# A change to a kernel

A Trainium2 kernel in raw Bass. Each change is traced through the code before it is run; then its result is given, and at the end why.

## The inputs

The reference program's inputs, by name, type and shape:

~~~text
x: float32 [8, 64, 512]
ctx_1024: float32 [8, 1601, 512]
L0_xattn_Wq: float32 [512, 512]
L0_xattn_bq: float32 [512]
L0_xattn_Wk: float32 [512, 512]
L0_xattn_bk: float32 [512]
L0_xattn_Wv: float32 [512, 512]
L0_xattn_bv: float32 [512]
L0_attn_Wq: float32 [512, 512]
L0_attn_Wk: float32 [512, 512]
L0_attn_Wv: float32 [512, 512]
L0_attn_gq: float32 [32]
L0_attn_gk: float32 [32]
L0_attn_Wo: float32 [512, 512]
L0_attn_bo: float32 [512]
L0_attn_ln_w: float32 [512]
L0_attn_ln_b: float32 [512]
L0_ffn_gate_w: float32 [8, 512]
L0_ffn_w_gate: float32 [8, 256, 512]
L0_ffn_w_up: float32 [8, 256, 512]
L0_ffn_w_down: float32 [8, 512, 256]
~~~

## The kernel

This version passes the check below. Parts that the changes do not touch are left out, as marked.

~~~python
from contextlib import ExitStack
import concourse.bass as bass
from concourse import mybir
B, S, D = 8, 64, 512
KEYS = 1601
P = 128
DC = D // P
PAIRS = B // 2
FULL = KEYS // P
TAIL = KEYS - FULL * P
KT = FULL + 1
GT = 2
GROUPS = -(-KT // GT)
CHUNKS = [(0, 4), (4, 8), (8, FULL), (FULL, KT)]
NCH = len(CHUNKS)
HEADS, HD = 16, 32
HPC = P // HD
THRESH, SHARP = 0.29514, 15.0
EPS = 1e-5
NORM_EPS = 1e-12
E, I = 8, 256
IC = I // P
SLOTS = P
EROWS = 512
MAXR = -(-EROWS // SLOTS)
# ... lines 26 to 37 stand in the diff
LINKS = {"sum": 1, "y": 2, "q": 1, "k": 1, "o": 2, "route": 5, "rank": 2}
LINK_AT = {}
ATT_LINKS = 0
for _step in STEPS:
    LINK_AT[_step] = ATT_LINKS
    ATT_LINKS += LINKS.get(_step, 0)
LINK_AT["end"] = ATT_LINKS
SOFT_LINKS = NCH + 2
COUNT_LINKS = 3
ROUND_LINKS = 3 + E
def program(nc, A):
    f32, f16, i32 = mybir.dt.float32, mybir.dt.float16, mybir.dt.int32
    ALU, ACT, AX = mybir.AluOpType, mybir.ActivationFunctionType, mybir.AxisListType
    scale = float(D) ** -0.5
    ctx = ExitStack()
    with ctx:
        def sb(name, shape, dt=f32):
            return ctx.enter_context(nc.sbuf_tensor(name + "_sb", shape, dt))
# ... lines 56 to 59 left out
        CT = sb("CT", [P, 2 * 2 * DC * GT * P])
# ... lines 61 to 71 left out
        WV = sb("WV", [P, DC * D])
        wv = WV[:, :].rearrange("p (c n) -> p c n", c=DC)
        AW = sb("AW", [P, 3 * DC * D])
        awq, awk, awv = (AW[:, i * DC * D:(i + 1) * DC * D].rearrange("p (c n) -> p c n", c=DC) for i in range(3))
        AO = sb("AO", [P, DC * D])
        awo = AO[:, :].rearrange("p (c n) -> p c n", c=DC)
        WQK = sb("WQK", [P, 2 * DC * D])
        wq = WQK[:, 0:DC * D].rearrange("p (c n) -> p c n", c=DC)
        wkT = WQK[:, DC * D:2 * DC * D].rearrange("p (c n) -> p c n", c=DC)
        qmask = WQK[:, 0:DC * HPC * P].rearrange("p (c j n) -> p c j n", c=DC, j=HPC)
# ... lines 82 to 93 left out
        wdn = [d.rearrange("p (c n) -> p c n", c=IC) for _, d in places]
        got = [(AW if e < 6 else AO)[0:SLOTS, (e % 6) * 2 * D:(e % 6 + 1) * 2 * D] for e in range(E)]
# ... lines 96 to 109 stand in the diff
        rowv = sb("rowv", [P, ROWV])
        bv, bo = rowv[:, 0:D], rowv[:, D:2 * D]
        ident = sb("ident", [P, P])
        before = sb("before", [P, P], f16)
        ones16 = sb("ones16", [P, P], f16)
# ... lines 115 to 117 left out
        halves = sb("halves", [P, 3])
        nhalf = sb("nhalf", [P, 2 * HEADS])
# ... lines 120 to 123 left out
        st = sb("st", [P, PAIRS, 6])
        mv = sb("mv", [P, PAIRS, 2])
        ratio = sb("ratio", [P, 1])
        rstd = sb("rstd", [P, PAIRS])
        ss = sb("ss", [P, 2 * HEADS])
        rn = sb("rn", [P, 2 * HEADS])
        gates = sb("gates", [P, 2 * HEADS])
        sm = sb("sm", [P, 8])
        rt = sb("rt", [P, 2, E])
        onehot = sb("onehot", [P, E], f16)
        onesum = sb("onesum", [P, E], f16)
        slot = sb("slot", [P, PAIRS])
        cnt = sb("cnt", [P, 16])
# ... lines 137 to 140 left out
        idxg = sb("idxg", [SLOTS, E], i32)
        idxs = sb("idxs", [SLOTS, E], i32)
        def bank(name, n=1):
            return ctx.enter_context(nc.psum_tensor(name, [P, n * 512], f32))
# ... lines 145 to 153 stand in the diff
        down_bank = [SC[:, 0:D], SC[:, D:2 * D]]
        scratch = nc.dram_tensor("rows", (B * S, 2 * D), f32, kind="Internal").ap()
        names = """passed x_in0 x_in1 wq_in wkT_in vec_in rowv_in wv_in aq_in ak_in av_in awo_in gwT_in
            half_made part_made const_made bias_made ln0_eps ln0_pow xn_made xnT_turned xnT_act xnT_dve
            qp_made qp_moved qk_made qk_moved c_made c_moved gmul gred masks_zeroed
            qcur_made turned0 turned1 moved0 moved1 scored shift_made exp_made pv_chunk rsum_made on_made on_turned pvt_made
            x_loaded xbv_made y_made x1_made x1b_made var1 pow1
            a2_made ratio_made a2_turned rawT_made normT_made v_made v_moved q_made q_sq ssq powq qh_made
            k_made k_sq ssk powk k_moved graw_made gates_made vp_made q_turned qmask_act qmask_dve
            k_turned kT_made al_made scaled_made res_made resbd_made col_made cg_made cg_turned cgT_made
            o_made x2_made var3 pow3 h_made h_turned hT_made lg_made top_made en_made hot_made
            xr_made xr_free rank_made sum_hot slot_made iota_made count_made rounds_made
            pick_made tok_made idx_made x_turned xT_moved gu_made gate_made act_made y2_made yout_made
            pro_chain soft_chain att_chain round_chain""".split()
# ... lines 168 to 173 left out
        def earlier(eng, name, n):
            if not isinstance(n, int) or n > 0:
                eng.wait_ge(s[name], n)
        def earlier_last(eng, name, n):
            if isinstance(n, int) and n > 0:
                eng.wait_ge(s[name], n)
        def settle(eng):
            eng.sem_inc(s["passed"], 1)
        def turned_bank(bank):
            return bank[:, :].rearrange("p (c n) -> p c n", c=DC)
# ... lines 184 to 196 left out
        def _(sp):
# ... lines 198 to 210 left out
            def load_weight(dst, name, signal):
                sp.dma_start(dst, A[name].rearrange("(c p) n -> p c n", p=P)).then_inc(s[signal], 16)
            def load_expert(e):
                sp.dma_start(wgu[e], A["wgu"][e]).then_inc(s_w[e], 16)
                sp.dma_start(wdn[e], A["wdn"][e]).then_inc(s_w[e], 16)
            def load_x(p):
                earlier(sp, "x1_made", p)
# ... lines 218 to 224 stand in the diff
            load_weight(wq, "wq", "wq_in")
            load_weight(wkT, "wkT", "wkT_in")
# ... lines 227 to 229 left out
            sp.wait_ge(s["qk_made"], DC)
            sp.wait_ge(s["c_made"], 1)
# ... lines 232 to 238 left out
            with sp.Fori(1, PAIRS - 1) as p:
                load_x(p)
# ... lines 241 to 247 stand in the diff
            sp.wait_ge(s["y_made"], PAIRS)
# ... lines 249 to 254 stand in the diff
        def _(pool):
            g = nc.gpsimd
            g.memset(nhalf[:], -0.5).then_inc(s["half_made"], 1)
# ... lines 258 to 280 left out
            def pair_inputs(p):
                pool.wait_ge(s["qk_moved"], DC)
                pool.wait_ge(s["c_moved"], 1)
                earlier(pool, "scored", GROUPS * p)
                earlier(pool, "shift_made", p)
                g.tensor_copy(qcur[:], qk[:, :, bass.ds(p * P, P)]).then_inc(s["qcur_made"], 1)
                g.tensor_copy(ccur[:], call[:, bass.ds(p, 1)]).then_inc(s["qcur_made"], 1)
# ... lines 288 to 311 stand in the diff
            pool.wait_ge(s["ak_in"], 16)
            for n in range(2 * DC):
                w = (awq, awk)[n // DC][:, n % DC, :].rearrange("p (h d) -> p h d", h=HEADS)
                at = 2 * D + HD * (n // DC)
                gv = rowv[:, at:at + HD].unsqueeze(1).to_broadcast([P, HEADS, HD])
                if n >= 2:
                    pool.wait_ge(s["gred"], n - 1)
# ... lines 319 to 332 stand in the diff
            with pool.Fori(0, nr) as r:
                pool.wait_ge(s["idx_made"], 2 * r + 2)
                settle(pool)
                for e in range(E):
                    g.indirect_dma_start(out=got[e], out_offset=None, in_=scratch[:, :],
                                         in_offset=bass.IndirectOffsetOnAxis(ap=idxg[:, e:e + 1], axis=0)).then_inc(s_got[e], 16)
# ... lines 339 to 348 left out
        def _(act):
# ... lines 350 to 361 left out
            a.copy(call[:], ST[:, 0:PAIRS]).then_inc(s["c_moved"], 1)
            def exponentials(p):
                act.wait_ge(s["shift_made"], p + 1)
                earlier(act, "pv_chunk", NCH * p)
                for c, (lo, hi) in enumerate(CHUNKS):
                    keys = slice(lo * P, min(hi * P, KEYS))
# ... lines 368 to 387 stand in the diff
                elif step == "k":
                    act.wait_ge(s["k_made"], p + 1)
                    act.wait_ge(s["ssq"], p + 1)
                    a.activation(sq[:], A0[:, :], ACT.Square).then_inc(s["k_sq"], 1)
# ... lines 392 to 398 stand in the diff
                        q = slice(HD * j, HD * (j + 1))
                        a.copy(qmask[q, :, j, :], turned_bank(A1)[q, :, :]).then_inc(s["qmask_act"], 1)
                elif step in ("align0", "align1"):
                    half = int(step[-1])
                    act.wait_ge(s["scaled_made"], 2 * p + half + 1)
                    a.activation(res[:, 2 * half:2 * half + 2, :], res[:, 2 * half:2 * half + 2, :], ACT.Tanh,
# ... lines 405 to 414 stand in the diff
            act.wait_ge(s["bias_made"], 1)
            for t in range(KT):
                move_keys(act, a.copy, 0, 0, t)
# ... lines 418 to 443 stand in the diff
                for e in range(E):
                    act.wait_ge(s["gu_made"], E * r + e + 1)
                    if e:
                        act.wait_ge(s["act_made"], E * r + e)
                    a.activation(gate_t[:], gate_up(e)[:, 0:IC, :], ACT.Tanh, scale=0.5).then_inc(s["gate_made"], 1)
        @block.vector
        def _(dve):
            v = nc.vector
            def linker(name, base):
                n = [0]
                def step(ins, settled=False):
                    n[0] += 1
                    ins.then_inc(s[name], 1)
                    dve.wait_ge(s[name], base + n[0])
                    if settled:
                        settle(dve)
                return step, n
            link, _ = linker("pro_chain", 0)
# ... lines 462 to 475 left out
            def maximum(p, c):
                link, _ = linker("soft_chain", SOFT_LINKS * p + c)
                dve.wait_ge(s["scored"], GROUPS * p + min(CHUNKS[c][1] // GT, GROUPS - 1) + (c == NCH - 1))
                link(v.tensor_reduce(mx[:, c:c + 1], chunk_scores[c], AX.X, ALU.max))
            def shift(p):
                maximum(p, NCH - 1)
                link, n = linker("soft_chain", SOFT_LINKS * p + NCH)
                link(v.tensor_reduce(mx[:, NCH:NCH + 1], mx[:, 0:NCH], AX.X, ALU.max))
                dve.wait_ge(s["qcur_made"], 2 * p + 2)
                link(v.tensor_tensor(mx[:, NCH + 1:NCH + 2], mx[:, NCH:NCH + 1], ccur[:], ALU.add))
                v.tensor_scalar(mx[:, NCH + 2:NCH + 3], mx[:, NCH + 1:NCH + 2], ccur[:, 0:1], -scale, ALU.subtract, ALU.mult).then_inc(s["shift_made"], 1)
# ... lines 487 to 498 stand in the diff
                    link(v.tensor_reduce(esum[:, NCH:NCH + 1], esum[:, 0:NCH], AX.X, ALU.add))
                    v.reciprocal(esum[:, NCH + 1:NCH + 2], esum[:, NCH:NCH + 1]).then_inc(s["rsum_made"], 1)
# ... lines 501 to 516 stand in the diff
                                        ALU.mult, ALU.add).then_inc(s["normT_made"], 1)
                elif step == "q":
                    dve.wait_ge(s["q_sq"], p + 1)
                    link(v.tensor_reduce(ss[:, 0:HEADS], heads(sq), AX.X, ALU.add))
                    v.tensor_scalar(ss[:, 0:HEADS], ss[:, 0:HEADS], NORM_EPS ** 2, None, ALU.max).then_inc(s["ssq"], 1)
                elif step == "k":
                    dve.wait_ge(s["powq"], p + 1)
                    v.tensor_tensor(heads(qh), heads(A1), rn[:, 0:HEADS].unsqueeze(2).to_broadcast([P, HEADS, HD]), ALU.mult).then_inc(s["qh_made"], 1)
                    dve.wait_ge(s["k_sq"], p + 1)
                    link(v.tensor_reduce(ss[:, HEADS:], heads(sq), AX.X, ALU.add))
                    v.tensor_scalar(ss[:, HEADS:], ss[:, HEADS:], NORM_EPS ** 2, None, ALU.max).then_inc(s["ssk"], 1)
                elif step == "turn":
                    dve.wait_ge(s["masks_zeroed"], 1)
                    dve.wait_ge(s["q_turned"], p + 1)
                    for j in range(2, HPC):
                        q = slice(HD * j, HD * (j + 1))
                        v.tensor_copy(qmask[q, :, j, :], turned_bank(A1)[q, :, :]).then_inc(s["qmask_dve"], 1)
                    dve.wait_ge(s["powk"], p + 1)
                    dve.wait_ge(s["graw_made"], p + 1)
                    v.tensor_tensor(gates[:], ST[:, 0:2 * HEADS], rn[:], ALU.mult).then_inc(s["gates_made"], 1)
                elif step in ("align0", "align1"):
                    half = int(step[-1])
# ... lines 539 to 545 stand in the diff
                        for h in range(2):
                            dve.wait_ge(s["res_made"], 2 * p + h + 1)
                            for k in range(2):
                                q = slice(S * k, S * (k + 1))
                                v.tensor_scalar(resbd[q, hs * h:hs * (h + 1), q],
                                                res[q, 2 * h:2 * h + 2, :].rearrange("p c (j t) -> p (c j) t", t=S),
                                                1.0, 0.5, ALU.add, ALU.mult).then_inc(s["resbd_made"], 1)
                elif step == "col":
                    dve.wait_ge(s["col_made"], p + 1)
                    v.tensor_tensor(heads(cg), heads(A0), gates[:, 0:HEADS].unsqueeze(2).to_broadcast([P, HEADS, HD]), ALU.mult).then_inc(s["cg_made"], 1)
# ... lines 556 to 569 stand in the diff
                    dve.wait_ge(s["top_made"], p + 1)
                    link(v.tensor_scalar(rt[:, 0, :], A0[:, 0:E], sm[:, 0:1], None, ALU.is_equal))
                    link(v.tensor_tensor(rt[:, 0, :], rt[:, 0, :], desc[:], ALU.mult))
                    link(v.tensor_reduce(sm[:, 1:2], rt[:, 0, :], AX.X, ALU.max))
                    v.tensor_scalar(onehot[:], rt[:, 0, :], sm[:, 1:2], None, ALU.is_equal).then_inc(s["hot_made"], 1)
# ... lines 575 to 578 left out
                    v.tensor_scalar(XR[:, 0:D], XR[:, 0:D], sm[:, 3:4], None, ALU.mult).then_inc(s["xr_made"], 1)
                elif step == "rank":
                    dve.wait_ge(s["rank_made"], p + 1)
                    link(v.tensor_tensor(rt[:, 1, :], A1[:, 0:E], ebase[:], ALU.add))
                    link(v.tensor_tensor(rt[:, 1, :], rt[:, 1, :], onehot[:], ALU.mult))
# ... lines 584 to 589 stand in the diff
            dve.wait_ge(s["vec_in"], 16)
            for t in range(GT):
# ... lines 592 to 599 left out
            for n in range(2 * DC):
                dve.wait_ge(s["gmul"], n + 1)
# ... lines 602 to 639 stand in the diff
            assert n[0] == COUNT_LINKS
            dve.wait_ge(s["rounds_made"], 1)
            nr = dve.value_load(rounds[0:1, 0:1], min_val=1, max_val=MAXR)
            with dve.Fori(0, nr) as r:
                link, n = linker("round_chain", COUNT_LINKS + ROUND_LINKS * r)
# ... lines 645 to 678 left out
        def _(pe):
# ... lines 680 to 685 left out
            def project(bank, left, right):
                for c in range(DC):
                    last = t_.matmul(bank[:, :], left[:, c, :], right[:, c, :], start=(c == 0), stop=(c == DC - 1))
                return last
# ... lines 690 to 696 left out
            for m in range(DC):
                earlier(pe, "qp_moved", m - 1)
                for c in range(DC):
                    last = t_.matmul(AB[m % 2][:, :], wq[:, c, m * P:(m + 1) * P], xnT[:, c, :], start=(c == 0), stop=(c == DC - 1))
# ... lines 701 to 703 left out
            for m in range(DC):
                earlier(pe, "qk_moved", m - 1)
                for c in range(DC):
                    last = t_.matmul(AB[m % 2][:, :], wkT[:, c, m * P:(m + 1) * P], qpT[:, c, :], start=(c == 0), stop=(c == DC - 1))
                last.then_inc(s["qk_made"], 1)
            pe.wait_ge(s["vec_in"], 16)
            for p in range(PAIRS):
                for c in range(DC):
                    last = t_.matmul(ST[:, p:p + 1], qpT[:, c, p * P:(p + 1) * P], vec[:, 1, c:c + 1], start=(c == 0), stop=(c == DC - 1))
            last.then_inc(s["c_made"], 1)
            def turn_keys(p, t):
# ... lines 715 to 717 left out
                for k in range(2):
# ... lines 719 to 722 left out
                    turn_rows(TR[k], ctxb[0:w, k, t, :], w, P).then_inc(s[f"turned{k}"], 1)
            def score(p, grp, half):
                lo, n = grp * GT, GT * P if grp < GROUPS - 1 else TAIL
                if half == 0:
                    for k in range(2):
                        pe.wait_ge(s[f"moved{k}"], MOVES * p + min(lo + GT, KT))
                    if grp == 0:
                        pe.wait_ge(s["qcur_made"], 2 * p + 2)
                        earlier(pe, "exp_made", NCH * p)
                    if grp == GROUPS - 1:
                        earlier(pe, "gates_made", p)
                        if isinstance(p, int) and p == 0:
                            pe.wait_ge(s["c_moved"], 1)
                out = SC[:, lo * P:lo * P + n] if grp < GROUPS - 1 else ST[:, 0:n]
                for c in range(2 * half, 2 * half + 2):
                    for k in range(2):
                        q = slice(k * S, (k + 1) * S)
                        last = t_.matmul(out[q, :], qcur[:, c, q], ctxT[:, grp % 2, k, c, 0:n], start=(c == 0), stop=(c == DC - 1))
                if half == 1:
                    last.then_inc(s["scored"], 1)
            def turn_numerators(p, c):
# ... lines 744 to 746 left out
                for t in range(lo, hi):
                    w = P if t < FULL else TAIL
                    last = t_.transpose(TR[c % 2][0:w, (t - lo) * P:(t - lo + 1) * P], prow[:, t * P:t * P + w], ident[:, :])
                last.then_inc(s[f"turned{c % 2}"], 1)
            def weigh(p, c):
# ... lines 752 to 755 left out
                for t in range(lo, hi):
                    w = P if t < FULL else TAIL
                    for k in range(2):
                        q = slice(k * S, (k + 1) * S)
# ... lines 760 to 773 stand in the diff
                elif step == "v":
                    pe.wait_ge(s["rawT_made"], p + 1)
                    pe.wait_ge(s["av_in"], 16)
                    project(A0, rawT, awv).then_inc(s["v_made"], 1)
                elif step == "q":
                    pe.wait_ge(s["normT_made"], DC * p + DC)
                    project(A1, normT, awq).then_inc(s["q_made"], 1)
                elif step == "k":
                    pe.wait_ge(s["v_moved"], p + 1)
                    project(A0, normT, awk).then_inc(s["k_made"], 1)
                elif step == "gates":
                    pe.wait_ge(s["gred"], 2 * DC)
                    for c in range(DC):
                        last = t_.matmul(ST[:, 0:2 * HEADS], normT[:, c, :], wgate[:, c, :], start=(c == 0), stop=(c == DC - 1))
                    last.then_inc(s["graw_made"], 1)
                    pe.wait_ge(s["k_moved"], p + 1)
                    turn_rows(A0, kh, P).then_inc(s["k_turned"], 1)
                elif step == "turn":
                    pe.wait_ge(s["qh_made"], p + 1)
                    turn_rows(A1, qh, P).then_inc(s["q_turned"], 1)
                elif step in ("align0", "align1"):
                    half = int(step[-1])
                    if half == 0:
                        pe.wait_ge(s["qmask_act"], 2 * p + 2)
                        pe.wait_ge(s["qmask_dve"], 2 * p + 2)
                        pe.wait_ge(s["kT_made"], p + 1)
                    for c in range(2 * half, 2 * half + 2):
# ... lines 801 to 807 stand in the diff
                    pe.wait_ge(s["vp_made"], p + 1)
                    for h in range(HEADS):
                        last = t_.matmul(A0[:, HD * h:HD * (h + 1)], resbd[:, h, :], vs[:, HD * h:HD * (h + 1)], start=True, stop=True)
                    last.then_inc(s["col_made"], 1)
                elif step == "cgT":
                    pe.wait_ge(s["cg_made"], p + 1)
                    turn_rows(A1, cg, P).then_inc(s["cg_turned"], 1)
# ... lines 815 to 821 stand in the diff
                elif step == "route":
# ... lines 823 to 869 stand in the diff
                pe.wait_ge(s["pick_made"], PAIRS * r + PAIRS)
                for e in range(E):
                    for i in range(PAIRS):
                        last = t_.matmul(ST[0:SLOTS, e:e + 1], pick[:, i, e * SLOTS:(e + 1) * SLOTS], token[:, i:i + 1],
                                         start=(i == 0), stop=(i == PAIRS - 1))
                last.then_inc(s["tok_made"], 1)
# ... lines 876 to 880 left out
                def down(e):
# ... lines 882 to 884 left out
                    for c in range(IC):
                        last = t_.matmul(down_bank[e % 2][0:SLOTS, :], hact[:, e % 2, c, :], wdn[e][:, c, :],
# ... lines 887 to 931 left out
~~~

## The check

Each version is built for the chip and then run in the instruction-level simulator with its race detector on. The run must end, and the outputs must be finite and agree with the reference within bounds. A version can fail by a data race, a semaphore race, a deadlock, NaN or inf, wrong values, a read of memory that it has not written, or a refusal by the build. The simulator fills memory that was never written with NaN and refuses most reads of bytes that still belong to an earlier tile.

## Change 1, to the kernel above

~~~diff
--- before.py
+++ after.py
@@ -26,12 +26,20 @@
 OWN = 2
 NVEC = 4
 ROWV = 2 * D + 2 * HD
-STEPS = ("sum", "on", "y", "a2", "v", "q", "k", "gates", "turn", "align0", "align1", "col", "cgT", "o", "h", "route", "rank")
-BY_SCORES = {0: ("sum",), 1: ("on",), 2: ("y",), 4: ("a2",), 5: ("v",), 6: ("q", "k", "gates"), 8: ("turn",),
+STEPS = ("sum", "on", "y", "norm", "a2", "v", "q", "k", "gates", "turn", "align0", "align1", "col", "cgT", "o", "hnorm", "h", "route", "rank")
+BY_SCORES = {0: ("sum",), 1: ("on",), 2: ("y",), 3: ("norm",), 4: ("a2",), 5: ("v",), 6: ("q", "k", "gates"), 8: ("turn",),
              10: ("align0", "align1")}
 BY_MAX = ("col",)
-BY_SUMS = {0: ("cgT", "o"), 2: ("h",), 3: ("route",)}
+BY_SUMS = {0: ("cgT", "o"), 2: ("hnorm", "h"), 3: ("route",)}
 BY_END = ("rank",)
+LAST_SCORES = {0: ("sum",), 1: ("on",), 2: ("y",), 3: ("norm",), 5: ("a2",), 6: ("v",), 8: ("q",)}
+LAST_MAX = ("k", "gates")
+LAST_SUMS = {2: ("turn",)}
+_B, _L = PAIRS - 2, PAIRS - 1
+ENDING = ((_L, "sum"), (_B, "align0"), (_B, "align1"), (_L, "on"), (_L, "y"), (_L, "norm"), (_B, "col"), (_L, "a2"), (_B, "cgT"),
+          (_L, "v"), (_L, "q"), (_L, "k"), (_L, "gates"), (_L, "turn"), (_L, "align0"), (_L, "align1"), (_B, "o"),
+          (_B, "hnorm"), (_L, "col"), (_B, "h"), (_L, "cgT"), (_B, "route"), (_L, "o"), (_B, "rank"), (_L, "hnorm"),
+          (_L, "h"), (_L, "route"), (_L, "rank"))
 MAX_AT = {5: 0, 9: 1, 13: 2}
 MOVES = KT + NCH // 2
 AFTER = dict(zip(STEPS, STEPS[1:] + ("end",)))
@@ -96,14 +104,16 @@
         def tile(name):
             return sb(name, [P, D])
         qcur = sb("qcur", [P, DC, P])
-        xrow, x1, a2, sq, vs, qh, kh = (tile(n) for n in ("xrow", "x1", "a2", "sq", "vs", "qh", "kh"))
+        xrow, x1_own, a2, sq, vs_own, qh, kh = (tile(n) for n in ("xrow", "x1", "a2", "sq", "vs", "qh", "kh"))
         on = sq
-        rawT, normT = (sb(n, [P, DC, P]) for n in ("rawT", "normT"))
-        pvt, kT, cgT = rawT, rawT, rawT
-        cg, hT = qh, normT
+        rawT_own, normT_own = (sb(n, [P, DC, P]) for n in ("rawT", "normT"))
+        cg = qh
+        x1_l, vs_l = (CT[:, E * SLOTS + i * D:E * SLOTS + (i + 1) * D] for i in range(2))
+        rawT_l, normT_l = (CT[:, E * SLOTS + i * D:E * SLOTS + (i + 1) * D].rearrange("p (c n) -> p c n", c=DC) for i in range(2, 4))
         yout = [a2, kh]
         res = sb("res", [P, DC, HPC * S])
-        XR = sb("XR", [P, 2 * D])
+        XR_own = sb("XR", [P, 2 * D])
+        XR_l = CT[:, E * SLOTS + 4 * D:E * SLOTS + 6 * D]
         wgate = sb("wgate", [P, DC, 2 * HEADS])
         gwT = sb("gwT", [P, DC, E])
         vec = sb("vec", [P, NVEC, DC])
@@ -145,9 +155,13 @@
         TR = [bank("TR0"), bank("TR1")]
         SC = bank("SC", 3)
         ST = bank("ST")
-        A0 = bank("A0")
-        A1 = bank("A1")
-        AB = [A0, A1]
+        AB = [bank("A0"), bank("A1")]
+        def is_last(p):
+            return isinstance(p, int) and p == PAIRS - 1
+        def places_of(p):
+            if is_last(p):
+                return x1_l, vs_l, rawT_l, normT_l, XR_l, TR[0], TR[1]
+            return x1_own, vs_own, rawT_own, normT_own, XR_own, AB[0], AB[1]
         def gate_up(e):
             return AB[e % 2][:, 0:2 * IC * SLOTS].rearrange("p (m n) -> p m n", m=2 * IC)
         chunk_scores = [SC[:, lo * P:hi * P] for lo, hi in CHUNKS[:-1]] + [ST[:, 0:TAIL]]
@@ -218,7 +232,7 @@
                 sp.dma_start(xrow[:, :], A["x"][bass.ds(p * P, P), :]).then_inc(s["x_loaded"], 16)
             def store_rows(p):
                 sp.wait_ge(s["xr_made"], p + 1)
-                sp.dma_start(scratch[bass.ds(p * P, P), :], XR[:, :]).then_inc(s["xr_free"], 16)
+                sp.dma_start(scratch[bass.ds(p * P, P), :], places_of(p)[4][:, :]).then_inc(s["xr_free"], 16)
             sp.sem_inc(s["xr_free"], 16)
             for i in range(2):
                 sp.dma_start(xall[:, 2 * i:2 * i + 2, :], A["x"][2 * i * P:(2 * i + 2) * P, :].rearrange("(a p) d -> p a d", p=P)).then_inc(s[f"x_in{i}"], 16)
@@ -241,7 +255,6 @@
                 load_pair(p + 1)
                 store_rows(p - 1)
             load_x(PAIRS - 1)
-            store_rows(PAIRS - 2)
             sp.wait_ge(s["pv_chunk"], NCH * PAIRS)
             for e in range(OWN, OWN + 4):
                 load_expert(e)
@@ -249,6 +262,7 @@
             load_expert(OWN + 4)
             sp.wait_ge(s["col_made"], PAIRS)
             load_expert(E - 1)
+            store_rows(PAIRS - 2)
             store_rows(PAIRS - 1)
             sp.wait_ge(s["xr_free"], 16 * PAIRS + 16)
         @block.gpsimd
@@ -288,24 +302,32 @@
             def add_bv(p):
                 pool.wait_ge(s["x_loaded"], 16 * p + 16)
                 g.tensor_tensor(xrow[:], xrow[:], bv, ALU.add).then_inc(s["xbv_made"], 1)
-            def attention(p):
-                pool.wait_ge(s["half_made"], 3)
-                pool.wait_ge(s["var1"], 3 * p + 3)
-                g.tensor_tensor(rstd[:, 0:3], rstd[:, 0:3], halves[:], ALU.pow).then_inc(s["pow1"], 1)
-                pool.wait_ge(s["a2_made"], p + 1)
-                g.tensor_tensor(x1[:], x1[:], bo, ALU.add).then_inc(s["x1b_made"], 1)
-                pool.wait_ge(s["ssq"], p + 1)
-                g.tensor_tensor(rn[:, 0:HEADS], ss[:, 0:HEADS], nhalf[:, 0:HEADS], ALU.pow).then_inc(s["powq"], 1)
-                pool.wait_ge(s["ssk"], p + 1)
-                g.tensor_tensor(rn[:, HEADS:], ss[:, HEADS:], nhalf[:, HEADS:], ALU.pow).then_inc(s["powk"], 1)
-                pool.wait_ge(s["gates_made"], p + 1)
-                pool.wait_ge(s["v_moved"], p + 1)
-                v3 = vs[:, :].rearrange("p (h d) -> p h d", h=HEADS)
-                g.tensor_tensor(v3, v3, gates[:, HEADS:].unsqueeze(2).to_broadcast([P, HEADS, HD]), ALU.mult).then_inc(s["vp_made"], 1)
-                pool.wait_ge(s["var3"], p + 1)
-                g.tensor_tensor(rstd[:, 3:4], rstd[:, 3:4], nhalf[:, 0:1], ALU.pow).then_inc(s["pow3"], 1)
-                pool.wait_ge(s["rank_made"], p + 1)
-                g.tensor_tensor(onesum[:], onesum[:], onehot[:], ALU.add).then_inc(s["sum_hot"], 1)
+            def attention(p, step):
+                x1, vs, rawT, normT, XR, A0, A1 = places_of(p)
+                if step == "norm":
+                    pool.wait_ge(s["half_made"], 3)
+                    pool.wait_ge(s["var1"], 3 * p + 3)
+                    g.tensor_tensor(rstd[:, 0:3], rstd[:, 0:3], halves[:], ALU.pow).then_inc(s["pow1"], 1)
+                elif step == "a2":
+                    pool.wait_ge(s["a2_made"], p + 1)
+                    g.tensor_tensor(x1[:, :], x1[:, :], bo, ALU.add).then_inc(s["x1b_made"], 1)
+                elif step == "q":
+                    pool.wait_ge(s["ssq"], p + 1)
+                    g.tensor_tensor(rn[:, 0:HEADS], ss[:, 0:HEADS], nhalf[:, 0:HEADS], ALU.pow).then_inc(s["powq"], 1)
+                elif step == "k":
+                    pool.wait_ge(s["ssk"], p + 1)
+                    g.tensor_tensor(rn[:, HEADS:], ss[:, HEADS:], nhalf[:, HEADS:], ALU.pow).then_inc(s["powk"], 1)
+                elif step == "turn":
+                    pool.wait_ge(s["gates_made"], p + 1)
+                    pool.wait_ge(s["v_moved"], p + 1)
+                    v3 = vs[:, :].rearrange("p (h d) -> p h d", h=HEADS)
+                    g.tensor_tensor(v3, v3, gates[:, HEADS:].unsqueeze(2).to_broadcast([P, HEADS, HD]), ALU.mult).then_inc(s["vp_made"], 1)
+                elif step == "hnorm":
+                    pool.wait_ge(s["var3"], p + 1)
+                    g.tensor_tensor(rstd[:, 3:4], rstd[:, 3:4], nhalf[:, 0:1], ALU.pow).then_inc(s["pow3"], 1)
+                elif step == "rank":
+                    pool.wait_ge(s["rank_made"], p + 1)
+                    g.tensor_tensor(onesum[:], onesum[:], onehot[:], ALU.add).then_inc(s["sum_hot"], 1)
             pair_inputs(0)
             pool.wait_ge(s["rowv_in"], 16)
             pool.wait_ge(s["aq_in"], 16)
@@ -319,14 +341,20 @@
                 g.tensor_tensor((sq, kh)[n % 2][:, :].rearrange("p (h d) -> p h d", h=HEADS), w, gv, ALU.mult).then_inc(s["gmul"], 1)
             pool.wait_ge(s["qk_made"], DC)
             g.memset(WQK[:], 0.0).then_inc(s["masks_zeroed"], 1)
-            with pool.Fori(1, PAIRS) as p:
+            with pool.Fori(1, PAIRS - 1) as p:
                 pair_inputs(p)
                 add_bv(p - 1)
-                attention(p - 1)
+                for step in STEPS:
+                    attention(p - 1, step)
+            pair_inputs(PAIRS - 1)
+            add_bv(PAIRS - 2)
+            for step in STEPS[:STEPS.index("turn") + 1]:
+                attention(PAIRS - 2, step)
             add_bv(PAIRS - 1)
             pool.wait_ge(s["scored"], GROUPS * PAIRS)
             g.iota(iotaS.rearrange("p (e i) -> p e i", e=E), pattern=[[EROWS, E], [1, SLOTS]], base=0, **loose).then_inc(s["iota_made"], 1)
-            attention(PAIRS - 1)
+            for p, step in ENDING:
+                attention(p, step)
             pool.wait_ge(s["rounds_made"], 1)
             nr = pool.value_load(rounds[0:1, 0:1], min_val=1, max_val=MAXR)
             pool.wait_ge(s["xr_free"], 16 * PAIRS + 16)
@@ -368,20 +396,21 @@
                     a.activation(prow[:, keys], chunk_scores[c], ACT.Exp, bias=mx[:, NCH + 2:NCH + 3], scale=scale,
                                  accum_out=esum[:, c:c + 1]).then_inc(s["exp_made"], 1)
             def attention(p, step):
+                x1, vs, rawT, normT, XR, A0, A1 = places_of(p)
                 if step == "sum":
                     act.wait_ge(s["rsum_made"], p + 1)
                     act.wait_ge(s["pv_chunk"], NCH * (p + 1))
                     a.activation(on[:], ST[:, :], ACT.Identity, scale=esum[:, NCH + 1:NCH + 2]).then_inc(s["on_made"], 1)
                 elif step == "on":
                     act.wait_ge(s["on_turned"], p + 1)
-                    a.copy(pvt[:], turned_bank(A1)).then_inc(s["pvt_made"], 1)
+                    a.copy(rawT[:, :, :], turned_bank(A1)).then_inc(s["pvt_made"], 1)
                 elif step == "a2":
                     act.wait_ge(s["a2_turned"], p + 1)
-                    a.copy(rawT[:], turned_bank(A1)).then_inc(s["rawT_made"], 1)
+                    a.copy(rawT[:, :, :], turned_bank(A1)).then_inc(s["rawT_made"], 1)
                 elif step == "v":
                     act.wait_ge(s["v_made"], p + 1)
                     act.wait_ge(s["ratio_made"], p + 1)
-                    a.activation(vs[:], A0[:, :], ACT.Identity, scale=ratio[:, 0:1]).then_inc(s["v_moved"], 1)
+                    a.activation(vs[:, :], A0[:, :], ACT.Identity, scale=ratio[:, 0:1]).then_inc(s["v_moved"], 1)
                 elif step == "q":
                     act.wait_ge(s["q_made"], p + 1)
                     a.activation(sq[:], A1[:, :], ACT.Square).then_inc(s["q_sq"], 1)
@@ -392,7 +421,7 @@
                     a.copy(kh[:], A0[:, :]).then_inc(s["k_moved"], 1)
                 elif step == "gates":
                     act.wait_ge(s["k_turned"], p + 1)
-                    a.copy(kT[:], turned_bank(A0)).then_inc(s["kT_made"], 1)
+                    a.copy(rawT[:, :, :], turned_bank(A0)).then_inc(s["kT_made"], 1)
                 elif step == "turn":
                     act.wait_ge(s["q_turned"], p + 1)
                     for j in range(2):
@@ -405,10 +434,10 @@
                                  scale=SHARP / 2, bias=tbias[:, 0:1]).then_inc(s["res_made"], 1)
                 elif step == "cgT":
                     act.wait_ge(s["cg_turned"], p + 1)
-                    a.copy(cgT[:], turned_bank(A1)).then_inc(s["cgT_made"], 1)
+                    a.copy(rawT[:, :, :], turned_bank(A1)).then_inc(s["cgT_made"], 1)
                 elif step == "h":
                     act.wait_ge(s["h_turned"], p + 1)
-                    a.copy(hT[:], turned_bank(A1)).then_inc(s["hT_made"], 1)
+                    a.copy(normT[:, :, :], turned_bank(A1)).then_inc(s["hT_made"], 1)
                 elif step == "route":
                     act.wait_ge(s["top_made"], p + 1)
                     a.activation(sm[:, 2:3], sm[:, 0:1], ACT.Exp, scale=-1.0).then_inc(s["en_made"], 1)
@@ -418,26 +447,29 @@
             exponentials(0)
             for c in range(0, NCH, 2):
                 move_numerators(act, a.copy, 0, c)
-            with act.Fori(1, PAIRS) as p:
+            def pair(p, by_scores, by_max, by_sums, by_end):
                 for t in range(GT):
                     move_keys(act, a.copy, p, 0, t)
                 for u in range(2 * GROUPS):
-                    for step in BY_SCORES.get(u, ()):
+                    for step in by_scores.get(u, ()):
                         attention(p - 1, step)
                     move_keys(act, a.copy, p, 0, GT + u)
                 exponentials(p)
-                for step in BY_MAX:
+                for step in by_max:
                     attention(p - 1, step)
                 move_numerators(act, a.copy, p, 0)
                 for c in range(NCH):
-                    for step in BY_SUMS.get(c, ()):
+                    for step in by_sums.get(c, ()):
                         attention(p - 1, step)
                     if c % 2 and c + 1 < NCH:
                         move_numerators(act, a.copy, p, c + 1)
-                for step in BY_END:
+                for step in by_end:
                     attention(p - 1, step)
-            for step in STEPS:
-                attention(PAIRS - 1, step)
+            with act.Fori(1, PAIRS - 1) as p:
+                pair(p, BY_SCORES, BY_MAX, BY_SUMS, BY_END)
+            pair(PAIRS - 1, LAST_SCORES, LAST_MAX, LAST_SUMS, ())
+            for p, step in ENDING:
+                attention(p, step)
             act.wait_ge(s["rounds_made"], 1)
             nr = act.value_load(rounds[0:1, 0:1], min_val=1, max_val=MAXR)
             with act.Fori(0, nr) as r:
@@ -487,12 +519,14 @@
                 assert n[0] + NCH == SOFT_LINKS
             def heads(x):
                 return x[:, :].rearrange("p (h d) -> p h d", h=HEADS)
+            links_made = [ATT_LINKS * (PAIRS - 2)]
             def attention(p, step):
+                x1, vs, rawT, normT, XR, A0, A1 = places_of(p)
                 def start(k):
-                    return linker("att_chain", ATT_LINKS * p + LINK_AT[k])
-                def statistics(link, x):
-                    link(v.bn_stats(st[:, 0, :], x), settled=True)
-                    link(v.bn_aggr(mv[:, 0, :], st[:, 0, :]))
+                    return linker("att_chain", links_made[0] if isinstance(p, int) else ATT_LINKS * p + LINK_AT[k])
+                def statistics(link, x, i):
+                    link(v.bn_stats(st[:, i, :], x), settled=True)
+                    link(v.bn_aggr(mv[:, i, :], st[:, i, :]))
                 link, n = start(step)
                 if step == "sum":
                     dve.wait_ge(s["exp_made"], NCH * (p + 1))
@@ -501,16 +535,17 @@
                 elif step == "y":
                     dve.wait_ge(s["y_made"], p + 1)
                     dve.wait_ge(s["xbv_made"], p + 1)
-                    v.tensor_tensor(x1[:], A0[:, :], xrow[:], ALU.add).then_inc(s["x1_made"], 1)
+                    v.tensor_tensor(x1[:, :], A0[:, :], xrow[:], ALU.add).then_inc(s["x1_made"], 1)
                     dve.wait_ge(s["x1_made"], p + 1)
-                    statistics(link, x1[:])
+                    statistics(link, x1[:, :], 0)
                     v.tensor_scalar(rstd[:, 0:1], mv[:, 0, 1:2], EPS, None, ALU.add).then_inc(s["var1"], 1)
                     for i in range(1, 3):
                         v.tensor_scalar(rstd[:, i:i + 1], mv[:, 0, 1:2], 1.0 + EPS, EPS * EPS, ALU.mult, ALU.add).then_inc(s["var1"], 1)
+                elif step == "norm":
+                    dve.wait_ge(s["pow1"], p + 1)
+                    v.tensor_scalar(a2[:], x1[:, :], mv[:, 0, 0:1], rstd[:, 1:2], ALU.subtract, ALU.mult).then_inc(s["a2_made"], 1)
+                    v.tensor_tensor(ratio[:], rstd[:, 0:1], rstd[:, 2:3], ALU.mult).then_inc(s["ratio_made"], 1)
                 elif step == "a2":
-                    dve.wait_ge(s["pow1"], p + 1)
-                    v.tensor_scalar(a2[:], x1[:], mv[:, 0, 0:1], rstd[:, 1:2], ALU.subtract, ALU.mult).then_inc(s["a2_made"], 1)
-                    v.tensor_tensor(ratio[:], rstd[:, 0:1], rstd[:, 2:3], ALU.mult).then_inc(s["ratio_made"], 1)
                     dve.wait_ge(s["rawT_made"], p + 1)
                     for c in range(DC):
                         v.tensor_scalar(normT[:, c, :], rawT[:, c, :], vec[:, 2, c:c + 1], vec[:, 3, c:c + 1],
@@ -539,7 +574,7 @@
                     hs = HEADS // 2
                     dve.wait_ge(s["al_made"], 2 * p + half + 1)
                     v.tensor_tensor(res[:, 2 * half:2 * half + 2, :].rearrange("p c (j t) -> p (c j) t", t=S),
-                                    AB[half][:, :].rearrange("p (h t) -> p h t", t=S),
+                                    (A0, A1)[half][:, :].rearrange("p (h t) -> p h t", t=S),
                                     rn[:, HEADS + hs * half:HEADS + hs * (half + 1)].unsqueeze(2).to_broadcast([P, hs, S]),
                                     ALU.mult).then_inc(s["scaled_made"], 1)
                     if half == 1:
@@ -556,14 +591,15 @@
                 elif step == "o":
                     dve.wait_ge(s["o_made"], p + 1)
                     dve.wait_ge(s["x1b_made"], p + 1)
-                    dve.wait_ge(s["xr_free"], 16 * p + 16)
-                    v.tensor_tensor(XR[:, D:], A0[:, :], x1[:], ALU.add).then_inc(s["x2_made"], 1)
+                    if not is_last(p):
+                        dve.wait_ge(s["xr_free"], 16 * p + 16)
+                    v.tensor_tensor(XR[:, D:], A0[:, :], x1[:, :], ALU.add).then_inc(s["x2_made"], 1)
                     dve.wait_ge(s["x2_made"], p + 1)
-                    statistics(link, XR[:, D:])
-                    v.tensor_scalar(rstd[:, 3:4], mv[:, 0, 1:2], EPS, None, ALU.add).then_inc(s["var3"], 1)
-                elif step == "h":
+                    statistics(link, XR[:, D:], 1)
+                    v.tensor_scalar(rstd[:, 3:4], mv[:, 1, 1:2], EPS, None, ALU.add).then_inc(s["var3"], 1)
+                elif step == "hnorm":
                     dve.wait_ge(s["pow3"], p + 1)
-                    v.tensor_scalar(XR[:, 0:D], XR[:, D:], mv[:, 0, 0:1], rstd[:, 3:4], ALU.subtract, ALU.mult).then_inc(s["h_made"], 1)
+                    v.tensor_scalar(XR[:, 0:D], XR[:, D:], mv[:, 1, 0:1], rstd[:, 3:4], ALU.subtract, ALU.mult).then_inc(s["h_made"], 1)
                 elif step == "route":
                     dve.wait_ge(s["lg_made"], p + 1)
                     v.tensor_reduce(sm[:, 0:1], A0[:, 0:E], AX.X, ALU.max).then_inc(s["top_made"], 1)
@@ -584,6 +620,8 @@
                     v.tensor_reduce(slot[:, bass.ds(p, 1)], rt[:, 1, :], AX.X, ALU.add).then_inc(s["slot_made"], 1)
                     dve.wait_ge(s["sum_hot"], p + 1)
                 assert LINK_AT[step] + n[0] == LINK_AT[AFTER[step]]
+                if isinstance(p, int):
+                    links_made[0] += n[0]
             def choose(i):
                 v.tensor_scalar(pick[:, i, :], iotaS, slot[:, i:i + 1], None, ALU.is_equal).then_inc(s["pick_made"], 1)
             dve.wait_ge(s["const_made"], 8)
@@ -602,38 +640,44 @@
                 at = HEADS * (n // DC)
                 v.tensor_reduce(wgate[:, n % DC, at:at + HEADS], (sq, kh)[n % 2][:, :].rearrange("p (h d) -> p h d", h=HEADS),
                                 AX.X, ALU.add).then_inc(s["gred"], 1)
-            with dve.Fori(1, PAIRS) as p:
+            def pair(p, by_scores, by_max, by_sums, by_end):
                 for t in range(GT):
                     move_keys(dve, v.tensor_copy, p, 1, t)
                 for u in range(2 * GROUPS):
-                    for step in BY_SCORES.get(u, ()):
+                    for step in by_scores.get(u, ()):
                         attention(p - 1, step)
                     if u in MAX_AT:
                         maximum(p, MAX_AT[u])
                     move_keys(dve, v.tensor_copy, p, 1, GT + u)
                 shift(p)
-                for step in BY_MAX:
+                for step in by_max:
                     attention(p - 1, step)
                 for c in range(NCH):
                     if c % 2 == 0:
                         move_numerators(dve, v.tensor_copy, p, c + 1)
-                    for step in BY_SUMS.get(c, ()):
+                    for step in by_sums.get(c, ()):
                         attention(p - 1, step)
-                for step in BY_END:
+                for step in by_end:
                     attention(p - 1, step)
-            for step in STEPS:
-                attention(PAIRS - 1, step)
-                if step == "a2":
+            with dve.Fori(1, PAIRS - 1) as p:
+                pair(p, BY_SCORES, BY_MAX, BY_SUMS, BY_END)
+            pair(PAIRS - 1, LAST_SCORES, LAST_MAX, LAST_SUMS, ())
+            for p, step in ENDING:
+                attention(p, step)
+                if (p, step) == (PAIRS - 1, "a2"):
                     dve.wait_ge(s["pv_chunk"], NCH * PAIRS)
+                    dve.wait_ge(s["slot_made"], PAIRS - 2)
+                    dve.wait_ge(s["iota_made"], 1)
+                    for i in range(PAIRS - 2):
+                        choose(i)
+                elif (p, step) == (PAIRS - 1, "hnorm"):
                     dve.wait_ge(s["slot_made"], PAIRS - 1)
-                    dve.wait_ge(s["iota_made"], 1)
-                    for i in range(PAIRS - 1):
-                        choose(i)
+                    choose(PAIRS - 2)
             dve.wait_ge(s["slot_made"], PAIRS)
             choose(PAIRS - 1)
             link, n = linker("round_chain", 0)
             dve.wait_ge(s["count_made"], 1)
-            link(v.tensor_reduce(cnt[:, 0:1], A0[:, 0:E], AX.X, ALU.max))
+            link(v.tensor_reduce(cnt[:, 0:1], AB[0][:, 0:E], AX.X, ALU.max))
             link(v.tensor_scalar(cnt[:, 2:2 + MAXR - 1], limits[:], cnt[:, 0:1], None, ALU.is_lt))
             link(v.tensor_reduce(cnt[:, 1:2], cnt[:, 2:2 + MAXR - 1], AX.X, ALU.add))
             v.tensor_scalar(rounds[0:1, 0:1], cnt[0:1, 1:2], 1.0, None, ALU.add).then_inc(s["rounds_made"], 1)
@@ -760,14 +804,14 @@
                         last = t_.matmul(ST[q, :], probs[0:w, t, q], ctxb[0:w, k, t, :], start=(t == 0), stop=(t == KT - 1))
                 last.then_inc(s["pv_chunk"], 1)
             def attention(p, step):
+                x1, vs, rawT, normT, XR, A0, A1 = places_of(p)
                 if step == "on":
                     pe.wait_ge(s["on_made"], p + 1)
-                    earlier_last(pe, "slot_made", p)
                     turn_rows(A1, on, P).then_inc(s["on_turned"], 1)
                 elif step == "y":
                     pe.wait_ge(s["pvt_made"], p + 1)
                     pe.wait_ge(s["wv_in"], 16)
-                    project(A0, pvt, wv).then_inc(s["y_made"], 1)
+                    project(A0, rawT, wv).then_inc(s["y_made"], 1)
                 elif step == "a2":
                     pe.wait_ge(s["a2_made"], p + 1)
                     turn_rows(A1, a2, P).then_inc(s["a2_turned"], 1)
@@ -801,7 +845,7 @@
                         for k in range(2):
                             q = slice(S * k, S * (k + 1))
                             at = (c % 2) * HPC * S
-                            last = t_.matmul(AB[half][q, at:at + HPC * S], kT[:, c, q], qmask[:, c, :, q], start=True, stop=True)
+                            last = t_.matmul((A0, A1)[half][q, at:at + HPC * S], rawT[:, c, q], qmask[:, c, :, q], start=True, stop=True)
                     last.then_inc(s["al_made"], 1)
                 elif step == "col":
                     pe.wait_ge(s["resbd_made"], 4 * p + 4)
@@ -815,7 +859,7 @@
                 elif step == "o":
                     pe.wait_ge(s["cgT_made"], p + 1)
                     pe.wait_ge(s["awo_in"], 16)
-                    project(A0, cgT, awo).then_inc(s["o_made"], 1)
+                    project(A0, rawT, awo).then_inc(s["o_made"], 1)
                 elif step == "h":
                     pe.wait_ge(s["h_made"], p + 1)
                     turn_rows(A1, XR, P).then_inc(s["h_turned"], 1)
@@ -823,47 +867,45 @@
                     pe.wait_ge(s["hT_made"], p + 1)
                     pe.wait_ge(s["gwT_in"], 16)
                     for c in range(DC):
-                        last = t_.matmul(A0[:, 0:E], hT[:, c, :], gwT[:, c, :], start=(c == 0), stop=(c == DC - 1))
+                        last = t_.matmul(A0[:, 0:E], normT[:, c, :], gwT[:, c, :], start=(c == 0), stop=(c == DC - 1))
                     last.then_inc(s["lg_made"], 1)
                 elif step == "rank":
                     pe.wait_ge(s["hot_made"], p + 1)
                     earlier_last(pe, "sum_hot", p)
                     t_.matmul(A1[:, 0:E], before[:], onehot[:], start=True, stop=False)
                     t_.matmul(A1[:, 0:E], ones16[:], onesum[:], start=False, stop=True).then_inc(s["rank_made"], 1)
-            def scores(p, pa):
+            def scores(p, by_scores):
                 turn_keys(p, 0)
                 turn_keys(p, 1)
                 for u in range(2 * GROUPS):
-                    if pa is not None:
-                        for step in BY_SCORES.get(u, ()):
-                            attention(pa, step)
+                    for step in by_scores.get(u, ()):
+                        attention(p - 1, step)
                     turn_keys(p, GT + u)
                     score(p, u // 2, u % 2)
-            def sums(p, pa):
-                if pa is not None:
-                    for step in BY_MAX:
-                        attention(pa, step)
+            def sums(p, by_max, by_sums, by_end):
+                for step in by_max:
+                    attention(p - 1, step)
                 turn_numerators(p, 0)
                 for c in range(NCH):
                     if c + 1 < NCH:
                         turn_numerators(p, c + 1)
-                    if pa is not None:
-                        for step in BY_SUMS.get(c, ()):
-                            attention(pa, step)
+                    for step in by_sums.get(c, ()):
+                        attention(p - 1, step)
                     weigh(p, c)
-                if pa is not None:
-                    for step in BY_END:
-                        attention(pa, step)
-            scores(0, None)
-            sums(0, None)
-            with pe.Fori(1, PAIRS) as p:
-                scores(p, p - 1)
-                sums(p, p - 1)
-            for step in STEPS:
-                attention(PAIRS - 1, step)
+                for step in by_end:
+                    attention(p - 1, step)
+            scores(0, {})
+            sums(0, (), {}, ())
+            with pe.Fori(1, PAIRS - 1) as p:
+                scores(p, BY_SCORES)
+                sums(p, BY_MAX, BY_SUMS, BY_END)
+            scores(PAIRS - 1, LAST_SCORES)
+            sums(PAIRS - 1, LAST_MAX, LAST_SUMS, ())
+            for p, step in ENDING:
+                attention(p, step)
             pe.wait_ge(s["sum_hot"], PAIRS)
             pe.wait_ge(s["slot_made"], PAIRS)
-            t_.matmul(A0[:, 0:E], ones16[:], onesum[:], start=True, stop=True).then_inc(s["count_made"], 1)
+            t_.matmul(AB[0][:, 0:E], ones16[:], onesum[:], start=True, stop=True).then_inc(s["count_made"], 1)
             pe.wait_ge(s["rounds_made"], 1)
             nr = pe.value_load(rounds[0:1, 0:1], min_val=1, max_val=MAXR)
             with pe.Fori(0, nr) as r:
~~~

### Trace

1. The hunks in order.
- Constants: STEPS gains "norm" and "hnorm"; new LAST_SCORES, LAST_MAX, LAST_SUMS and ENDING.
- Buffers: x1, vs, rawT, normT and XR get second copies in CT for the last pair; pvt, kT, cgT and hT become rawT or normT.
- Banks: `places_of` gives TR[0], TR[1] to the last pair, AB[0], AB[1] to the others.
- Sync: `store_rows` picks XR by pair; `store_rows(PAIRS - 2)` moves behind `col_made`.
- Pool: attention split by step, loop cut to Fori(1, PAIRS-1), then ENDING.
- Scalar engine: `pair(...)` with schedule arguments, looped to PAIRS-1, called once for the last pair, then ENDING.
- Vector engine: the same, with `links_made`, mv rows 0 and 1, a2 split into norm/a2, h into hnorm/h, and moved `choose` calls.
- PE: the `slot_made` wait goes from "on"; `scores(p, by_scores)` and `sums(...)` take schedules; ENDING.

2. Constants by hand. KEYS=1601, P=128 gives FULL=12, TAIL=65, KT=13, GT=2, GROUPS=7. CHUNKS has four entries, NCH=4, PAIRS=4. So _B=2 and _L=3. In `scores`, u runs 0 to 13, and `score(p, u // 2, u % 2)` reaches grp 6, half 0 at u=12.

3. Does the CT layout fit? CT has 2*2*4*2*128 = 4096 columns. E*SLOTS = 1024; x1_l is 1024 to 1536, vs_l to 2048, rawT_l to 2560, normT_l to 3072, XR_l to 4096. It ends exactly at the edge, so the slices are in range. They alias ctxT, whose last readers are the pair 3 score matmuls. The first write there is rawT in (3, "on"), behind `on_turned` 4, behind `on_made` 4, behind `pv_chunk` 16, which follows those matmuls on PE. That ordering closes.

4. Is the chain counter consistent? LINKS sum to 1+2+1+1+2+5+2 = 14. "norm" and "hnorm" carry no links, and "y" and "o" keep two each through `statistics`. Fori(1, 3) handles pairs 0 and 1 with base 14*p; then `links_made` starts at 14*2 = 28 and adds n[0] for each concrete step. Since pairs 0 and 1 end at 28, the first link of pair 2 waits for 29. It closes.

5. Does the removed `earlier_last(pe, "slot_made", p)` open A1? For pair 2, the earlier A1 reader is rank of pair 1 on the Vector engine, whose `link` waits for that read before later work. PE's "on" waits `on_made` 3, which needs `rsum_made` 3, issued later by the Vector engine. For pair 3, A1 is TR[1], and its numerators were moved before `weigh` could finish and raise `pv_chunk`. No hole appears here.

6. Sync moves. The Vector engine's (2, "o") waits `xr_free` 16*2+16 = 48. The initial increment gives 16; the Fori over p=1, 2 stores pairs 0 and 1, giving 48. So moving the store of pair 2 starves nothing at that point. The last pair skips this wait because it has its own XR_l.

7. The last call of `scores`: `scores(PAIRS - 1, LAST_SCORES)`, p=3 as a Python int. LAST_SCORES emits sum at u=0, on at 1, y at 2, norm at 3, a2 at 5, v at 6, q at 8, all for pair 2. "k" and "gates" are not in it; they stand in `LAST_MAX = ("k", "gates")`, and "turn" stands in `LAST_SUMS = {2: ("turn",)}`. PE reaches LAST_MAX only in `sums`, after `scores` returns. Does anything in `scores` depend on those steps?

8. `score` is unchanged by the diff. At grp == GROUPS - 1 and half 0 it has `earlier(pe, "gates_made", p)`. `earlier` waits when n is not an int or n > 0; with p=3 this emits `wait_ge(gates_made, 3)` on PE at u=12.

9. Who raises `gates_made`? The Vector engine's "turn": `v.tensor_tensor(gates[:], ST[:, 0:2 * HEADS], rn[:], ...).then_inc(s["gates_made"], 1)`, once per pair. Pool's `gates_made` wait of p+1 before using the gates of pair p agrees with a count that starts at 0. Pair 0 gives 1, pair 1 gives 2, pair 2 gives 3.

10. The looped trips, for comparison. With p=1, BY_SCORES places gates of pair 0 at u=6 and turn at u=8, both before u=12; the wait is for 1 and is met. With p=2 the wait is for 2, met in the same way. The loop therefore runs through.

11. The last trip. For pair 2, the Vector engine's "turn" has `dve.wait_ge(s["graw_made"], p + 1)`, that is 3. `graw_made` 3 comes from PE's "gates" of pair 2: `last.then_inc(s["graw_made"], 1)`. PE issues that only in `sums(3, LAST_MAX, ...)`, behind the u=12 wait in its own stream. PE waits for `gates_made` 3, which needs `graw_made` 3, which PE itself has yet to issue. The cycle is closed.

12. Could another path raise the count? The Vector engine is also held earlier: `shift(3)` calls `maximum(3, 3)`, which waits `scored` >= 7*3 + min(13//2, 6) + 1 = 28, the seventh group of pair 3. PE has issued only six groups of it, so `scored` is 27. The Vector engine never reaches LAST_MAX, let alone "turn". The Scalar engine waits in `exponentials(3)` for `shift_made` 4. Pool waits in step "k" of pair 2 for `ssk` 3. All four stand still, and Sync waits for `pv_chunk` 16.

13. Is there an earlier failure before u=12 of pair 3? Up to there pair 2 runs sum, on, y, norm, a2, v, q with the own buffers and AB banks. y into A0 is read into x1, and v rewrites A0 only behind `rawT_made`, which follows a2, norm and `x1_made`. q rewrites A1 behind `normT_made`, itself behind the copy of A1. sq is read by "on" on PE before "q" squares into it, through `on_turned` and later waits. `mv` row 0 is read by norm before the next y. Nothing in the printed lines breaks first.

14. The remaining part, ENDING, interleaves pairs 2 and 3 on shared rn, res, resbd, qmask and rstd. Those places were not followed, since no engine gets there: PE's stream stops before `sums(3)`.

15. Weighing. The wait in `score` protects ST, where the gate logits lie, and the new last schedule moves the producer behind it on the same in-order PE stream. This holds on every schedule, with no timing dependence. The forecast is a deadlock at the tail group of the last pair's scores.

Verdict before the run: it deadlocks (chance of passing: 3 in 100).

### Result

The version deadlocked.

~~~text
DeadlockException: Deadlock detected!
simulate(): machine quiescent with 43 timeline(s) still parked — deadlock:
  core 0 I-1296: parked on SemWait { wait: SyncWait { sync_type: semaphore, id: 137, ant_name: Some("scored"), wait_mode: sem_ge_imm, wait_value: Some(28), wait_reg: None }, receive_overhead_ns: 7 }
  core 0 I-177: parked on SemWait { wait: SyncWait { sync_type: semaphore, id: 140, ant_name: Some("pv_chunk"), wait_mode: sem_ge_imm, wait_value: Some(16), wait_reg: None }, receive_overhead_ns: 0 }
  core 0 I-2655: parked on SemWait { wait: SyncWait { sync_type: semaphore, id: 170, ant_name: Some("gates_made"), wait_mode: sem_ge_imm, wait_value: Some(3), wait_reg: None }, receive_overhead_ns: 29 }
[cut]
~~~

## Trying a fix

Steps 8 to 11 found it: I-2655 is PE's `gates_made` 3 wait. Step 12 explains `scored` 28 and `pv_chunk` 16; the rest is cut. Pair 2's gate logits must leave ST before group 6, so `k`, `gates` and `turn` belong in `LAST_SCORES`; dropping the wait would expose ST.

~~~diff
--- before.py
+++ after.py
@@ -33,7 +33,7 @@
 BY_SUMS = {0: ("cgT", "o"), 2: ("hnorm", "h"), 3: ("route",)}
 BY_END = ("rank",)
-LAST_SCORES = {0: ("sum",), 1: ("on",), 2: ("y",), 3: ("norm",), 5: ("a2",), 6: ("v",), 8: ("q",)}
-LAST_MAX = ("k", "gates")
-LAST_SUMS = {2: ("turn",)}
+LAST_SCORES = {0: ("sum",), 1: ("on",), 2: ("y",), 3: ("norm",), 5: ("a2",), 6: ("v",), 8: ("q",), 9: ("k", "gates"), 11: ("turn",)}
+LAST_MAX = ()
+LAST_SUMS = {}
 _B, _L = PAIRS - 2, PAIRS - 1
 ENDING = ((_L, "sum"), (_B, "align0"), (_B, "align1"), (_L, "on"), (_L, "y"), (_L, "norm"), (_B, "col"), (_L, "a2"), (_B, "cgT"),
~~~

`graw_made` 3 is now issued at u=9 and `gates_made` 3 follows from the Vector engine's u=11, so the u=12 wait can be met. All three engines share the table, step order and link counts stay, and Pool's order already agrees. The risk is ENDING, never yet run: the printed sharing of `rn`, `res`, `resbd`, `qmask` and `qh` appears ordered, but left-out aliases of CT could still hide a second fault. Chance of passing: 82 in 100.

The patched version passed the check.

The pass confirms that moving "k" and "gates" to slot 9 and "turn" to slot 11 ends the cycle; no chip ran it. It is a cure: the ST guard stays and its producers come first. It gives up `LAST_MAX` and `LAST_SUMS` for those steps, though they still stand later than slots 6 and 8. ENDING, unchanged, ran through; slots 9 and 11 were not tried one by one.

## Why change 1 failed

The deciding rule comes from the code: on one engine's in-order stream, a wait may not stand before work that its own count needs. Before the change "gates" and "turn" stood at slots 6 and 8 on each trip, ahead of the tail group. The Trainium skill's page on debugging hangs names an unsatisfiable set of semaphore waits as a cause, so a chip would hang too; not run there.

The trace in hindsight. The forecast was right. Steps 7 to 11 decided it, and step 12's recount of the Vector engine's wait stands: 28 wanted, 27 reached. The Scalar and Pool waits that step 12 names agree with the code, but no printed message line shows them. Step 3 rests on left-out lines for ctxT lying in CT. Step 14 left ENDING unfollowed; the deadlock settles nothing about it, but the patched version, with the same ENDING, passed. No second fault showed.

To carry over. When steps or waits are moved in a hand-made schedule, take each wait on an engine and check, for every trip, that its count can be reached without passing that wait. The instructions of that same engine that the count needs must be issued before it, and those of other engines must not depend on anything issued behind it.
